# A change to a kernel

A Trainium2 kernel in raw Bass for eight cores. Each change is traced through the code before it is run; then its result is given, and at the end why.

## The inputs

The reference program's inputs, by name, type and shape, before any split over the cores:

~~~text
L0_attn_x: float32 [2, 8192, 1024]
L0_attn_Wq: float32 [1024, 1024]
L0_attn_bq: float32 [1024]
L0_attn_Wk: float32 [1024, 1024]
L0_attn_bk: float32 [1024]
L0_attn_We: float32 [16, 200, 20]
L0_attn_Wr: float32 [16, 200, 20]
L0_attn_Wc: float32 [40, 64]
L0_attn_bc: float32 [64]
L0_attn_Wo: float32 [1024, 1024]
L0_attn_bo: float32 [1024]
L0_ffn_w_gate: float32 [2816, 1024]
L0_ffn_w_up: float32 [2816, 1024]
L0_ffn_w_down: float32 [1024, 2816]
L1_attn_Wi: float32 [1024, 1024]
L1_attn_Wf: float32 [1024, 1024]
L1_attn_Wg: float32 [1024, 1024]
L1_attn_conv_i: float32 [1024, 4]
L1_attn_conv_f: float32 [1024, 4]
L1_attn_g_norm_weight: float32 [1024]
L1_attn_Wo: float32 [1024, 1024]
L1_ffn_We: float32 [8, 1024, 1024]
L1_ffn_be: float32 [8, 1024]
L1_ffn_Wg: float32 [1024, 8]
L1_ffn_bg: float32 [8]
~~~

## The kernel

This version passes the check below. Parts that the changes do not touch are left out, as marked.

~~~python
import numpy as np
import concourse.bass as bass
import concourse.mybir as mybir
from concourse.alu_op_type import AluOpType
from concourse.bass_utils import run_bass_kernel_spmd
F32 = mybir.dt.float32
BF16 = mybir.dt.bfloat16
AF = mybir.ActivationFunctionType
AX = mybir.AxisListType
ALU = AluOpType
D = 1024
KC = D // 128
H = 16
DKH = 64
LOWR = 20
LEN = 200
LEN2 = LEN - 128
IFF = 2816
ICH = IFF // 128
NEXP = 8
WARM = 128
def _split(total, step):
    out, o = [], 0
    while o < total:
        n = min(step, total - o)
        out.append((o, n))
        o += n
    return out
class P:
    pass
def build_program(T_MAIN):
    TP = WARM + T_MAIN
    NT = TP // 128
    NTM = T_MAIN // 128
    GRA = _split(TP, 512)
    GRM = _split(T_MAIN, 512)
    NSL = _split(IFF, 512)
    nc = bass.Bass("TRN2", target_bir_lowering=False)
    pin = {}
    def din(name, shape):
        pin[name] = nc.dram_tensor(name, list(shape), F32, kind="ExternalInput").ap()
# ... lines 42 to 52 left out
    yout = nc.dram_tensor("y", [T_MAIN, D], F32, kind="ExternalOutput").ap()
    s_scr = nc.dram_tensor("s_scr", [TP, D], F32, kind="Internal").ap()
    x1_scr = nc.dram_tensor("x1_scr", [TP, D], F32, kind="Internal").ap()
    s1_scr = nc.dram_tensor("s1_scr", [T_MAIN, D], F32, kind="Internal").ap()
    wgu_scr = nc.dram_tensor("wgu_scr", [2 * ICH * 128, KC * 128], BF16, kind="Internal").ap()
    wd_scr = nc.dram_tensor("wd_scr", [KC * 128, ICH * 128], BF16, kind="Internal").ap()
    groups = {}
    def alloc(group, name, shape, dtype=F32):
        g = nc.sbuf_tensor(name, list(shape), dtype)
        groups.setdefault(group, []).append(g)
        return g.__enter__()
    def free_group(group):
        for g in reversed(groups.pop(group)):
            g.__exit__(None, None, None)
    sems = {}
    def sm(name):
        if name not in sems:
            sems[name] = nc.semaphore(name).__enter__()
        return sems[name]
    def wt(e, name, v):
        if v > 0:
            e.wait_ge(sm(name), v)
    pp = [nc.psum_tensor("pp%d" % i, [128, 512], F32).__enter__() for i in range(8)]
# ... lines 76 to 85 left out
    bn6 = alloc("all", "ln_bn6", (128, 12))
    mv = alloc("all", "ln_mv", (128, 2))
    var = alloc("all", "ln_var", (128, 1))
    qb = P()
    qb.amax = alloc("B", "q_amax", (128, 64))
    qb.scale = alloc("B", "q_scale", (128, 64))
    qb.v = alloc("B", "q_v", (128, D))
    qb.f1 = alloc("B", "q_f1", (128, D))
    qb.g = alloc("B", "q_g", (128, D))
    qb.sg = alloc("B", "q_sg", (128, D), BF16)
    wst = [alloc("A", "wst%d" % i, (128, D)) for i in range(2)]
    sst = alloc("A", "sst", (128, D))
    wq_sb = alloc("A", "wq_sb", (128, KC * D), BF16)
    wk_sb = alloc("A", "wk_sb", (128, KC * D), BF16)
    wo_sb = alloc("A", "wo_sb", (128, KC * D), BF16)
    ablk = alloc("A", "ablk", (128, KC * 128), BF16)
# ... lines 102 to 105 left out
    wrl_sb = alloc("W1", "wrl_sb", (128, 2 * LOWR), BF16)
    wc_sb = alloc("W1", "wc_sb", (LOWR, 2 * DKH), BF16)
    wet_sb = alloc("W1", "wet_sb", (LOWR, 2 * DKH), BF16)
    free_group("W1")
    QA = 2048
    qa = P()
    qa.amax = alloc("Aq", "qa_amax", (128, QA // 16))
    qa.scale = alloc("Aq", "qa_scale", (128, QA // 16))
    qa.v2 = [alloc("Aq", "qa_v%d" % i, (128, QA)) for i in range(2)]
    qa.f1 = alloc("Aq", "qa_f1", (128, QA))
    qa.g = alloc("Aq", "qa_g", (128, QA))
    qa.sg2 = [alloc("Aq", "qa_sg%d" % i, (128, QA), BF16) for i in range(2)]
    wstA = [alloc("Aq", "wstA%d" % i, (128, QA)) for i in range(2)]
    wqqA = alloc("Aq", "wqqA", (128, QA), BF16)
    recst = [alloc("Aq", "recst%d" % i, (128, 1408), BF16) for i in range(2)]
    GA = 512
    xnT = alloc("A2", "xnT", (128, KC * GA), BF16)
    qnT = alloc("A2", "qnT", (128, KC * GA), BF16)
    knT = alloc("A2", "knT", (128, KC * GA), BF16)
    mT = alloc("A2", "mT", (128, KC * GA), BF16)
    qss = alloc("A2", "qss", (128, H))
# ... lines 127 to 130 left out
    qf = alloc("A2", "qf", (128, D))
# ... lines 132 to 137 left out
    xqbf = alloc("B2", "xqbf", (128, D), BF16)
    tmpf = alloc("B2", "tmpf", (128, D))
# ... lines 140 to 142 left out
    h_sl = alloc("B2", "h_sl", (128, 1024))
# ... lines 144 to 186 left out
    for src, base in (("wg_nat", 0), ("wu_nat", ICH)):
# ... lines 188 to 192 left out
    NJ = len(wjobs)
    def job_width(j):
        return 1408 if wjobs[j][0] == "wd_nat" else 2 * D
    def job_loads(j):
        return sum(1 if wjobs[i][0] == "wd_nat" else 2 for i in range(j % 2, j + 1, 2))
    def job_tx(j):
        return job_loads(j)
    def steps_at(t):
        return [s for s in (2 * t, 2 * t + 1) if s < NJ]
    steps_end = [s for s in range(2 * NT, NJ + 1)]
    def group_of(t):
        return t // 4
    def sst_loads(u):
        return 16 * (u + 1 if u < 4 else 4 + 2 * (u - 3))
    BIAS = [("bq", bq_sb, D), ("bk", bk_sb, D), ("bo", bo_sb, D), ("bgE", bg_sb, NEXP)]
    def seg(j2, c, base, w):
        return j2[:, :].rearrange("p (j c) -> p j c", c=c)[:, :, base:base + w]
    def blocks(ap, c=128):
        return ap.rearrange("p (j c) -> p j c", c=c)
    XB = [xbuf2[:, 0:D], xbuf2[:, D:2 * D], xb4ext[:, 0:D], xb4ext[:, D:2 * D]]
    XD = [xbuf2[:, 0:D], xbuf2[:, D:2 * D], xde[:, 0:D], xde[:, D:2 * D]]
    def meet(e, k, last=None):
        if last is None:
            e.drain().then_inc(sm("meet"), 1)
        e.wait_ge(sm("meet"), 5 * k)
    def sp_program(e):
# ... lines 219 to 221 left out
        for u, (nm, dst, w) in enumerate(BIAS):
            wt(e, "sst_cast", u)
            e.dma_start(out=sst[0:1, 0:w], in_=pin[nm][:]).then_inc(sm("sst_ld"), 16)
        e.dma_start(out=xg_sb[0:128, 0:D], in_=pin["xg"][0:128, :]).then_inc(sm("xg_ld"), 16)
        e.dma_start(out=xg_sb[0:LEN2, D:2 * D], in_=pin["xg"][128:LEN, :]).then_inc(sm("xg_ld"), 16)
# ... lines 227 to 230 left out
        for i in range(2 * H):
            src = pin["WeL"] if i % 2 == 0 else pin["WrL"]
            wt(e, "sst_cast", 5 + i)
            e.dma_start(out=sst[0:128, 0:LOWR], in_=src[i // 2, 0:128, :]).then_inc(sm("sst_ld"), 16)
            e.dma_start(out=sst[0:LEN2, LOWR:2 * LOWR],
                        in_=src[i // 2, 128:LEN, :]).then_inc(sm("sst_ld"), 16)
        e.wait_ge(sm("mwarm_ld"), 16)
        e.wait_ge(sm("bc_ld"), 16)
        meet(e, 1)
        def job_out(j, i, n):
            rp = j % 2
            F = D if n == 2 else 1408
            before = job_tx(j) - n + i
            e.wait_ge(sm("wqq_full"), j + 1)
            wt(e, "rec_st%d" % rp, 16 * before)
            e.dma_start_transpose(blocks(recst[rp][:, 0:F]),
                                  blocks(wqqA[:, F * i:F * (i + 1)])).then_inc(sm("rec_tx%d" % rp), 16)
        def job_outs(j):
            n = 1 if wjobs[j][0] == "wd_nat" else 2
            for i in range(n):
                job_out(j, i, n)
        for t in range(NT):
            ti, g = t % 4, group_of(t)
# ... lines 254 to 259 left out
            wt(e, "k_mm", 2 * (t - 3))
            e.dma_start_transpose(seg(xnT, GA, 128 * ti, 128), blocks(xnbf[:, :])).then_inc(sm("xnT_tx"), 16)
            e.wait_ge(sm("qn_full"), t + 1)
            wt(e, "m_mm", KC * g)
            e.dma_start_transpose(seg(qnT, GA, 128 * ti, 128), blocks(qn_bf[:, :])).then_inc(sm("qnT_tx"), 16)
            e.wait_ge(sm("kn_full"), t + 1)
            e.dma_start_transpose(seg(knT, GA, 128 * ti, 128), blocks(kn_bf[:, :])).then_inc(sm("knT_tx"), 16)
            if ti == 3 or t == NT - 1:
                for t2 in range(4 * g, t + 1):
                    e.wait_ge(sm("s_full"), t2 + 1)
                    e.dma_start(out=s_scr[128 * t2:128 * (t2 + 1), :], in_=qf[:]).then_inc(sm("s_st"), 16)
        for s in steps_end:
            job_outs(s - 1)
        e.wait_ge(sm("s_st"), 16 * NT)
        e.wait_ge(sm("rec_st0"), 16 * job_tx(NJ - 2))
        e.wait_ge(sm("rec_st1"), 16 * job_tx(NJ - 1))
        meet(e, 2)
        for dst, base, nm in ((wgT, 0, "wgT_ld"), (wuT, ICH, "wuT_ld")):
            for sl in range(ICH):
                e.dma_start(out=seg(dst, IFF, 128 * sl, 128),
                            in_=blocks(wgu_scr[128 * (base + sl):128 * (base + sl + 1), :])).then_inc(sm(nm), 16)
        for sl in range(KC):
            e.dma_start(out=seg(wdT, D, 128 * sl, 128),
                        in_=blocks(wd_scr[128 * sl:128 * (sl + 1), :])).then_inc(sm("wdT_ld"), 16)
        def hq_out(t):
            par = t % 2
            for sb in range(3):
                u = 3 * t + sb
                nblk = 8 if sb < 2 else 6
                e.wait_ge(sm("hq_full"), u + 1)
                if sb == 0:
                    wt(e, "d_mm", t - 1)
                e.dma_start_transpose(hqT[:, :].rearrange("p (j c) -> p j c", c=256)[
                    :, 8 * sb:8 * sb + nblk, 128 * par:128 * (par + 1)],
                    blocks(xqbf[:, 0:128 * nblk])).then_inc(sm("hqT_tx%d" % par), 16)
# ... lines 295 to 345 left out
    def act_program(e):
        for c in range(3 * KC):
            src = pin[("Wq", "Wk", "Wo0")[c // KC]]
            wt(e, "wst_cast", c - 1)
            e.dma_start(out=wst[c % 2][:], in_=src[128 * (c % KC):128 * (c % KC + 1), :]).then_inc(
                sm("wst_ld%d" % (c % 2)), 16)
        for i, p in ((0, 128), (1, LEN2)):
            e.wait_ge(sm("lng_var"), i + 1)
            e.activation(out=var[0:p, :], in_=var[0:p, :], func=AF.Sqrt).then_inc(sm("lng_sd"), 1)
        for i in range(2 * H):
            h, half = i // 2, i % 2
# ... lines 357 to 359 left out
            e.activation(out=wet_sb[:, DKH * half:DKH * (half + 1)], in_=pp[0][0:LOWR, 0:DKH],
                         func=AF.Copy).then_inc(sm("wet_full"), 1)
            blk = ablk if half == 0 else bblk
            j = h // 2
            e.wait_ge(sm("ab_mm"), i + 1)
            e.wait_ge(sm("fill"), 4)
            e.activation(out=blk[64 * par:64 * (par + 1), 128 * j + 64 * par:128 * j + 64 * (par + 1)],
                         in_=pp[1][64 * par:64 * (par + 1), 0:DKH], func=AF.Copy).then_inc(sm("ab_full"), 1)
        meet(e, 1)
        def job_in(j):
            par, F = j % 2, job_width(j)
            wt(e, "wsgn", j - 1)
            if wjobs[j][0] == "wd_nat":
                _, sl, half = wjobs[j]
                e.dma_start(out=wstA[par][:, 0:F],
                            in_=pin["wd_nat"][128 * sl:128 * (sl + 1), 1408 * half:1408 * (half + 1)]).then_inc(
                    sm("wstA_ld%d" % par), 16)
            else:
                src, _, sls = wjobs[j]
                for i, sl in enumerate(sls):
                    e.dma_start(out=wstA[par][:, D * i:D * (i + 1)],
                                in_=pin[src][128 * sl:128 * (sl + 1), :]).then_inc(sm("wstA_ld%d" % par), 16)
            e.wait_ge(sm("wstA_ld%d" % par), 16 * job_loads(j))
            wt(e, "wqq_full", j - 1)
            e.activation(out=qa.v2[par][:, 0:F], in_=wstA[par][:, 0:F], func=AF.Abs).then_inc(sm("wabs"), 1)
            e.activation(out=qa.sg2[par][:, 0:F], in_=wstA[par][:, 0:F], func=AF.Sign).then_inc(sm("wsgn"), 1)
        def job_store(j):
            rp = j % 2
            if wjobs[j][0] == "wd_nat":
                _, sl, half = wjobs[j]
                e.wait_ge(sm("rec_tx%d" % rp), 16 * job_tx(j))
                e.dma_start(out=wd_scr[128 * sl:128 * (sl + 1), 1408 * half:1408 * (half + 1)],
                            in_=recst[rp][:, 0:1408]).then_inc(sm("rec_st%d" % rp), 16)
            else:
                _, base, sls = wjobs[j]
                for i, sl in enumerate(sls):
                    e.wait_ge(sm("rec_tx%d" % rp), 16 * (job_tx(j) - 1 + i))
                    e.dma_start(out=wgu_scr[128 * (base + sl):128 * (base + sl + 1), :],
                                in_=recst[rp][:, 0:D]).then_inc(sm("rec_st%d" % rp), 16)
        for t in range(NT):
            ti, g = t % 4, group_of(t)
            for s in steps_at(t):
                job_in(s)
                if s > 0:
                    job_store(s - 1)
            e.wait_ge(sm("ln0_var"), t + 1)
            e.activation(out=var[:, :], in_=var[:, :], func=AF.Sqrt).then_inc(sm("ln0_sd"), 1)
            for n in range(2):
                e.wait_ge(sm("q_mm"), 2 * t + n + 1)
                if t > 0:
                    e.wait_ge(sm("kn_full"), t)
                if ti == 0 and t > 0:
                    e.wait_ge(sm("s_st"), 16 * t)
                e.activation(out=qf[:, 512 * n:512 * (n + 1)], in_=pp[n][:], func=AF.Copy).then_inc(sm("qf_full"), 1)
            e.wait_ge(sm("q_ss"), t + 1)
            e.activation(out=qrv[:], in_=qss[:], func=AF.Sqrt).then_inc(sm("q_sd"), 1)
            for n in range(2):
                e.wait_ge(sm("k_mm"), 2 * t + n + 1)
                e.wait_ge(sm("qn_full"), t + 1)
                e.activation(out=qf[:, 512 * n:512 * (n + 1)], in_=pp[2 + n][:], func=AF.Copy).then_inc(sm("kf_full"), 1)
            e.wait_ge(sm("k_ss"), t + 1)
            e.activation(out=qrv[:], in_=qss[:], func=AF.Sqrt).then_inc(sm("k_sd"), 1)
            if ti == 3 or t == NT - 1:
                for t2 in range(4 * g, t + 1):
                    for n in range(2):
# ... lines 425 to 429 left out
                        ins = e.activation(out=qf[:, 512 * n:512 * (n + 1)], in_=pp[5 + n][:], func=AF.Copy)
                        if n == 1:
                            ins.then_inc(sm("s_full"), 1)
                        else:
                            ins.then_inc(sm("s_half"), 1)
        for s in steps_end:
            if s < NJ:
                job_in(s)
            job_store(s - 1)
        meet(e, 2)
        def gu_out(t):
            for sb in range(3):
                sls = NSL[2 * sb:2 * sb + 2]
                u = 3 * t + sb
                for si, (so, sn) in enumerate(sls):
                    e.wait_ge(sm("gu_mm"), u + 1)
                    if u > 0:
                        e.wait_ge(sm("hv"), u)
                        e.wait_ge(sm("hs"), u)
                    e.activation(out=h_sl[:, 512 * si:512 * si + sn], in_=pp[si][:, 0:sn],
                                 func=AF.Silu).then_inc(sm("h_silu"), 1)
                w = sum(sn for _, sn in sls)
                e.wait_ge(sm("h_full"), 2 * (u + 1))
                wt(e, "q_done", 1 + t + 1 + u if t < NT - 1 else NT + u)
                e.activation(out=qb.v[:, 0:w], in_=h_sl[:, 0:w], func=AF.Abs).then_inc(sm("hv"), 1)
                e.activation(out=qb.sg[:, 0:w], in_=h_sl[:, 0:w], func=AF.Sign).then_inc(sm("hs"), 1)
        def d_out(t):
            for n in range(2):
                e.wait_ge(sm("d_mm"), t + 1)
                if t > 0:
                    e.wait_ge(sm("x1_mul"), t)
                e.activation(out=g_t[:, 512 * n:512 * (n + 1)], in_=pp[6 + n][:], func=AF.Silu).then_inc(sm("g_full"), 1)
        for t in range(NT):
            e.wait_ge(sm("xn32_full"), t + 1)
            if t > 0:
                e.wait_ge(sm("q_done"), t + 3 * max(t - 1, 0))
            e.activation(out=qb.v[:, :], in_=tmpf[:], func=AF.Abs).then_inc(sm("xv"), 1)
            e.activation(out=qb.sg[:, :], in_=tmpf[:], func=AF.Sign).then_inc(sm("xs"), 1)
            if t >= 1:
                gu_out(t - 1)
            if t >= 2:
                d_out(t - 2)
        gu_out(NT - 1)
        d_out(NT - 2)
# ... lines 474 to 485 left out
        for t in range(NT):
            e.wait_ge(sm("ln1_var"), t + 1)
            e.activation(out=var[:, :], in_=var[:, :], func=AF.Sqrt).then_inc(sm("ln1_sd"), 1)
        for tm in range(NTM):
            zs = z_sb[:, NEXP * tm:NEXP * (tm + 1)]
            e.wait_ge(sm("z_mm"), tm + 1)
            e.activation(out=zs, in_=pp[3][:, 0:NEXP], func=AF.Copy).then_inc(sm("z_full"), 1)
            e.wait_ge(sm("znm"), tm + 1)
            e.wait_ge(sm("alp_ge"), tm + 1)
            e.activation(out=zscr[:], in_=zs, func=AF.Exp, bias=znm[:, 0:1], scale=1.0).then_inc(sm("z_exp"), 1)
            e.wait_ge(sm("zdf"), tm + 1)
            e.activation(out=zm2[:], in_=zm2[:], func=AF.Exp).then_inc(sm("z_exp2"), 1)
        def wim_ld(m, wi):
            c = 3 * m + wi
            src = pin[("Wi", "Wf", "Wgr")[wi]][:, 128 * m:128 * (m + 1)].rearrange("(a p) c -> p a c", p=128)
            if c < 2:
                e.wait_ge(sm("wg1_cast"), KC - 1 + c)
            else:
                e.wait_ge(sm("wim_cast"), c - 1)
            e.dma_start(out=blocks(wstC[c % 2][:, :]), in_=src).then_inc(sm("wstC_ld%d" % (c % 2)), 16)
        for m in range(KC):
            for wi in range(3):
# ... lines 508 to 543 left out
    def dve_program(e):
# ... lines 545 to 549 left out
        for u, (nm, dst, w) in enumerate(BIAS):
# ... lines 551 to 556 left out
        e.wait_ge(sm("sst_ld"), sst_loads(4))
        e.tensor_copy(out=wc_sb[:], in_=sst[0:LOWR, 0:2 * DKH]).then_inc(sm("sst_cast"), 1)
        stat = [0]
        def ln_stats(x, p, slot, nm, i):
            a, b = ln_ab[0:p, 2 * slot:2 * slot + 1], ln_ab[0:p, 2 * slot + 1:2 * slot + 2]
            e.bn_stats(out=bn6[0:p, 0:6], in_=x[:, 0:512]).then_inc(sm("ln_bn"), 1)
            e.bn_stats(out=bn6[0:p, 6:12], in_=x[:, 512:D]).then_inc(sm("ln_bn"), 1)
            stat[0] += 1
            e.wait_ge(sm("ln_bn"), 2 * stat[0])
            e.bn_aggr(out=mv[0:p, :], in_=bn6[0:p, 0:12]).then_inc(sm("ln_mv"), 1)
            e.wait_ge(sm("ln_mv"), stat[0])
            e.tensor_scalar(out=var[0:p, :], in0=mv[0:p, 1:2], scalar1=1e-5, scalar2=None,
                            op0=ALU.add).then_inc(sm(nm + "_var"), 1)
            e.wait_ge(sm(nm + "_sd"), i + 1)
            e.reciprocal(out=a, in_=var[0:p, :]).then_inc(sm("ln_a"), 1)
            e.wait_ge(sm("ln_a"), stat[0])
            e.scalar_tensor_tensor(out=b, in0=mv[0:p, 0:1], scalar=-1.0, in1=a,
                                   op0=ALU.mult, op1=ALU.mult).then_inc(sm("ln_b"), 1)
            e.wait_ge(sm("ln_b"), stat[0])
            return a, b
        for i, p in ((0, 128), (1, LEN2)):
# ... lines 578 to 580 left out
            e.tensor_scalar(out=xng_sb[0:p, D * i:D * (i + 1)], in0=x, scalar1=a, scalar2=b,
                            op0=ALU.mult, op1=ALU.add).then_inc(sm("xng_full"), 1)
        for i in range(2 * H):
            dst = wel_sb if i % 2 == 0 else wrl_sb
            e.wait_ge(sm("sst_ld"), sst_loads(5 + i))
            wt(e, "we_mm", i - 1)
            e.tensor_copy(out=dst[:], in_=sst[0:128, 0:2 * LOWR]).then_inc(sm("sst_cast"), 1)
        meet(e, 1)
        step = [0]
        def inc(ins):
            ins.then_inc(sm("q_step"), 1)
            step[0] += 1
        def quant(q, v, sg, out, F, done):
            nb = F // 16
            v3 = blocks(v, 16)
            inc(e.tensor_reduce(out=q.amax[:, 0:nb], in_=v3, axis=AX.X, op=ALU.max))
            e.wait_ge(sm("q_step"), step[0])
            inc(e.tensor_scalar(out=q.scale[:, 0:nb], in0=q.amax[:, 0:nb], scalar1=1.0 / 6.0, scalar2=1e-12,
                                op0=ALU.mult, op1=ALU.max))
            e.wait_ge(sm("q_step"), step[0])
            inc(e.reciprocal(out=q.amax[:, 0:nb], in_=q.scale[:, 0:nb]))
            e.wait_ge(sm("q_step"), step[0])
            inc(e.tensor_tensor(out=v3, in0=v3, in1=q.amax[:, 0:nb].unsqueeze(2).broadcast_to([128, nb, 16]),
                                op=ALU.mult))
            e.wait_ge(sm("q_step"), step[0])
            inc(e.tensor_scalar(out=q.g[:, 0:F], in0=v, scalar1=5.0, scalar2=2.0, op0=ALU.is_gt, op1=ALU.mult))
            for thr in (2.5, 3.5):
                e.wait_ge(sm("q_step"), step[0])
                inc(e.scalar_tensor_tensor(out=q.g[:, 0:F], in0=v, scalar=thr, in1=q.g[:, 0:F],
                                           op0=ALU.is_gt, op1=ALU.add))
            inc(e.tensor_scalar(out=q.f1[:, 0:F], in0=v, scalar1=0.25, scalar2=None, op0=ALU.is_gt))
            for thr in (0.75, 1.25, 1.75):
                e.wait_ge(sm("q_step"), step[0])
                inc(e.scalar_tensor_tensor(out=q.f1[:, 0:F], in0=v, scalar=thr, in1=q.f1[:, 0:F],
                                           op0=ALU.is_gt, op1=ALU.add))
            e.wait_ge(sm("q_step"), step[0])
            inc(e.scalar_tensor_tensor(out=q.g[:, 0:F], in0=q.f1[:, 0:F], scalar=0.5, in1=q.g[:, 0:F],
                                       op0=ALU.mult, op1=ALU.add))
            e.wait_ge(sm("q_step"), step[0])
            inc(e.tensor_tensor(out=q.g[:, 0:F], in0=q.g[:, 0:F], in1=sg, op=ALU.mult))
            e.wait_ge(sm("q_step"), step[0])
            e.tensor_tensor(out=blocks(out, 16), in0=blocks(q.g[:, 0:F], 16),
                            in1=q.scale[:, 0:nb].unsqueeze(2).broadcast_to([128, nb, 16]),
                            op=ALU.mult).then_inc(sm(done), 1)
        def job_quant(j):
            par, F = j % 2, job_width(j)
            e.wait_ge(sm("wabs"), j + 1)
            e.wait_ge(sm("wsgn"), j + 1)
            for rp in range(2):
                if j - 1 - rp >= 0:
                    jj = j - 1 - rp
                    e.wait_ge(sm("rec_tx%d" % (jj % 2)), 16 * job_tx(jj))
            quant(qa, qa.v2[par][:, 0:F], qa.sg2[par][:, 0:F], wqqA[:, 0:F], F, "wqq_full")
        def l2norm(t, dst, nm, full):
            inc(e.tensor_tensor(out=qb.v[:], in0=qf[:], in1=qf[:], op=ALU.mult))
            e.wait_ge(sm("q_step"), step[0])
            if nm == "k":
                e.wait_ge(sm("q_sd"), t + 1)
            e.tensor_reduce(out=qss[:], in_=blocks(qb.v[:, :], DKH), axis=AX.X, op=ALU.add).then_inc(sm(nm + "_ss"), 1)
            e.wait_ge(sm(nm + "_sd"), t + 1)
            inc(e.tensor_scalar(out=qrv[:], in0=qrv[:], scalar1=1e-12, scalar2=None, op0=ALU.max))
            e.wait_ge(sm("q_step"), step[0])
            inc(e.reciprocal(out=qrv[:], in_=qrv[:]))
            e.wait_ge(sm("q_step"), step[0])
            wt(e, nm + "nT_tx", 16 * t)
            e.tensor_tensor(out=blocks(dst[:, :], DKH), in0=blocks(qf[:, :], DKH),
                            in1=qrv[:, :].unsqueeze(2).broadcast_to([128, H, DKH]),
                            op=ALU.mult).then_inc(sm(full), 1)
        for t in range(NT):
            ti, g = t % 4, group_of(t)
            for s in steps_at(t):
                if s > 0:
                    job_quant(s - 1)
            e.wait_ge(sm("x_ld%d" % (t % 2)), 16 * (t // 2 + 1))
            a, b = ln_stats(XB[t % 2], 128, t, "ln0", t)
            wt(e, "xnT_tx", 16 * t)
            e.tensor_scalar(out=xnbf[:], in0=XB[t % 2], scalar1=a, scalar2=b,
                            op0=ALU.mult, op1=ALU.add).then_inc(sm("xnbf_full"), 1)
            e.wait_ge(sm("qf_full"), 2 * (t + 1))
            l2norm(t, qn_bf, "q", "qn_full")
            e.wait_ge(sm("kf_full"), 2 * (t + 1))
            l2norm(t, kn_bf, "k", "kn_full")
            if ti == 3 or t == NT - 1:
                gn = 128 * (ti + 1)
                for jj in range(KC):
                    e.wait_ge(sm("m_mm"), KC * g + jj + 1)
                    if g > 0:
                        e.wait_ge(sm("s_mm"), 8 * g)
                    e.tensor_scalar(out=mT[:, GA * jj:GA * jj + gn], in0=pp[4][:, 0:gn], scalar1=bc_sb[:, 0:1],
                                    scalar2=None, op0=ALU.add).then_inc(sm("mT_full"), 1)
        for s in steps_end:
            job_quant(s - 1)
        meet(e, 2)
        def gu_quant(t):
            for sb in range(3):
                sls = NSL[2 * sb:2 * sb + 2]
                u = 3 * t + sb
                w = sum(sn for _, sn in sls)
                for si, (so, sn) in enumerate(sls):
                    e.wait_ge(sm("h_silu"), 2 * u + si + 1)
                    e.tensor_tensor(out=h_sl[:, 512 * si:512 * si + sn], in0=h_sl[:, 512 * si:512 * si + sn],
                                    in1=pp[2 + si][:, 0:sn], op=ALU.mult).then_inc(sm("h_full"), 1)
                e.wait_ge(sm("hv"), u + 1)
                e.wait_ge(sm("hs"), u + 1)
                nx = min(t + 2, NT)
                for par in range(2):
                    e.wait_ge(sm("xqT_tx%d" % par), 16 * ((nx + 1 - par) // 2))
                if sb > 0:
                    e.wait_ge(sm("hqT_tx%d" % (t % 2)), 16 * (3 * (t // 2) + sb))
                elif t > 0:
                    e.wait_ge(sm("hqT_tx%d" % ((t - 1) % 2)), 16 * 3 * ((t - 1) // 2 + 1))
                quant(qb, qb.v[:, 0:w], qb.sg[:, 0:w], xqbf[:, 0:w], w, "hq_full")
                e.wait_ge(sm("hq_full"), u + 1)
                e.sem_inc(sm("q_done"), 1)
        for t in range(NT):
            e.wait_ge(sm("xb_ld%d" % (t % 4)), 16 * (t // 4 + 1))
            if t > 0:
                e.wait_ge(sm("xs"), t)
            e.tensor_scalar(out=tmpf[:], in0=XB[t % 4], scalar1=ln_ab[:, 2 * t:2 * t + 1],
                            scalar2=ln_ab[:, 2 * t + 1:2 * t + 2], op0=ALU.mult, op1=ALU.add).then_inc(sm("xn32_full"), 1)
            e.wait_ge(sm("xv"), t + 1)
            e.wait_ge(sm("xs"), t + 1)
            if t >= 2:
                e.wait_ge(sm("hqT_tx%d" % (t % 2)), 16 * 3 * ((t - 2) // 2 + 1))
            elif t == 1:
                e.wait_ge(sm("xqT_tx0"), 16)
            quant(qb, qb.v[:, :], qb.sg[:, :], xqbf[:, :], D, "xq_full")
            e.wait_ge(sm("xq_full"), t + 1)
            e.sem_inc(sm("q_done"), 1)
            if t >= 1:
                gu_quant(t - 1)
        gu_quant(NT - 1)
        meet(e, 3)
        for c in range(KC):
            e.wait_ge(sm("wstC_ld%d" % (c % 2)), 16 * (c // 2 + 1))
# ... lines 716 to 719 left out
        for t in range(NT):
# ... lines 721 to 723 left out
            e.tensor_scalar(out=xnbf_c[:], in0=XB[t % 2], scalar1=a, scalar2=b,
                            op0=ALU.mult, op1=ALU.add).then_inc(sm("xnc_full"), 1)
        for tm in range(NTM):
            zs = z_sb[:, NEXP * tm:NEXP * (tm + 1)]
# ... lines 728 to 731 left out
            inc(e.tensor_reduce(out=zm1[:], in_=zs, axis=AX.X, op=ALU.max))
            e.wait_ge(sm("q_step"), step[0])
            inc(e.tensor_scalar(out=zscr[:], in0=zs, scalar1=zm1[:, 0:1], scalar2=-1e30,
                                op0=ALU.is_ge, op1=ALU.mult))
            e.wait_ge(sm("q_step"), step[0])
            inc(e.tensor_tensor(out=zscr[:], in0=zscr[:], in1=zs, op=ALU.add))
            e.wait_ge(sm("q_step"), step[0])
            inc(e.tensor_reduce(out=zm2[:], in_=zscr[:], axis=AX.X, op=ALU.max))
            e.wait_ge(sm("q_step"), step[0])
            e.tensor_scalar(out=als, in0=zs, scalar1=zm2[:, 0:1], scalar2=None, op0=ALU.is_ge).then_inc(sm("alp_ge"), 1)
            e.tensor_scalar(out=znm[:], in0=zm1[:], scalar1=-1.0, scalar2=None, op0=ALU.mult).then_inc(sm("znm"), 1)
            e.tensor_tensor(out=zm2[:], in0=zm2[:], in1=zm1[:], op=ALU.subtract).then_inc(sm("zdf"), 1)
            e.wait_ge(sm("z_exp2"), tm + 1)
            inc(e.tensor_scalar(out=zm2[:], in0=zm2[:], scalar1=1.0, scalar2=None, op0=ALU.add))
            e.wait_ge(sm("q_step"), step[0])
            inc(e.reciprocal(out=zm2[:], in_=zm2[:]))
            e.wait_ge(sm("z_exp"), tm + 1)
            e.wait_ge(sm("alp_ge"), tm + 1)
            inc(e.tensor_tensor(out=als, in0=als, in1=zscr[:], op=ALU.mult))
            e.wait_ge(sm("q_step"), step[0])
            e.tensor_scalar_mul(out=als, in0=als, scalar1=zm2[:, 0:1]).then_inc(sm("alpha"), 1)
        e.memset(sqacc[:], 0.0).then_inc(sm("sq_zero"), 1)
# ... lines 754 to 895 left out
        def proj(out, bias, lhs, w, n, done):
            e.matmul(out[:], ones1[:], bias[0:1, 512 * n:512 * (n + 1)], start=True, stop=False)
            for k in range(KC):
                ins = e.matmul(out[:], lhs(k), w[:, D * k + 512 * n:D * k + 512 * (n + 1)],
                               start=False, stop=(k == KC - 1))
            ins.then_inc(sm(done), 1)
# ... lines 902 to 904 left out
            def xl(k):
                return xnT[:, GA * k + 128 * ti:GA * k + 128 * (ti + 1)]
# ... lines 907 to 925 left out
                    def ml(k):
                        return mT[:, GA * k + 128 * tj:GA * k + 128 * (tj + 1)]
# ... lines 928 to 950 left out
        def down(t):
            par = t % 2
            e.wait_ge(sm("hqT_tx%d" % par), 16 * 3 * (t // 2 + 1))
            e.wait_ge(sm("wdT_ld"), 16 * KC)
            wt(e, "g_full", 2 * t)
            for k in range(ICH):
                for n in range(2):
                    ins = e.matmul(pp[6 + n][:], hqT[:, 256 * k + 128 * par:256 * k + 128 * (par + 1)],
                                   wdT[:, D * k + 512 * n:D * k + 512 * (n + 1)],
                                   start=(k == 0), stop=(k == ICH - 1))
            ins.then_inc(sm("d_mm"), 1)
# ... lines 962 to 1039 left out
def _host_stage(inputs, T_MAIN, L):
    x = np.asarray(inputs["L0_attn_x"], dtype=np.float32)
    B = x.shape[0]
    idx = np.linspace(0.0, L - 1, LEN).astype(np.int32)
    def chan(a, w):
        return np.ascontiguousarray(a.reshape(KC, 128, w).transpose(1, 0, 2).reshape(128, KC * w))
    f32 = {k: np.asarray(v, np.float32) for k, v in inputs.items()}
    shared = {
# ... lines 1048 to 1051 left out
        "bc": np.tile(f32["L0_attn_bc"], 2).reshape(128, 1),
# ... lines 1053 to 1076 left out
def kernel(**inputs):
    T_MAIN, L = 2048, 8192
    in_maps, B, per_b = _host_stage(inputs, T_MAIN, L)
    nc = build_program(T_MAIN)
    res = run_bass_kernel_spmd(nc, in_maps, core_ids=list(range(B * per_b)))
    shards = [np.asarray(r["y"]) for r in res.results]
    return np.stack([np.concatenate(shards[b * per_b:(b + 1) * per_b], axis=0)
                     for b in range(B)], axis=0)
~~~

## The check

Each version is built for the chip and then run in the instruction-level simulator with its race detector on. The run must end, and the outputs must be finite and agree with the reference within bounds. A version can fail by a data race, a semaphore race, a deadlock, NaN or inf, wrong values, a read of memory that it has not written, or a refusal by the build. The simulator fills memory that was never written with NaN and refuses most reads of bytes that still belong to an earlier tile. The race detector takes semaphore waits and drains, with what follows from them, as order. Queue order serves between TensorE's matmuls and transposes, except in the row-tile case below; on another engine it does not order a compute instruction's write after an earlier compute instruction's read, whatever the distance. It also counts as data races, when nothing orders them, two engines on one PSUM bank and 32-partition quadrant, reads included; two matmuls from different row tiles of one tiling mode into one bank and quadrant; and two Pool instructions in which different Q7 cores both read or both write the same 16 partitions, the cores being counted from each operand's start partition. A wait on an engine's compute instruction covers its earlier compute instructions. Most reads of SBUF or PSUM bytes last written under another tensor's name are refused, padding included.

## Change 1, to the kernel above

~~~diff
--- before.py
+++ after.py
@@ -19,6 +19,9 @@
 ICH = IFF // 128
 NEXP = 8
 WARM = 128
+SIXTH = float(np.float32(1.0 / 6.0) * np.float32(1.0 + 2.0 ** -22))
+BIGK = 2.0 ** 22
+BIGMIN = 1.2 * 2.0 ** 22
 def _split(total, step):
     out, o = [], 0
     while o < total:
@@ -89,10 +92,10 @@
     qb = P()
     qb.amax = alloc("B", "q_amax", (128, 64))
     qb.scale = alloc("B", "q_scale", (128, 64))
-    qb.v = alloc("B", "q_v", (128, D))
-    qb.f1 = alloc("B", "q_f1", (128, D))
-    qb.g = alloc("B", "q_g", (128, D))
-    qb.sg = alloc("B", "q_sg", (128, D), BF16)
+    qb.xn = alloc("B", "q_xn", (128, D))
+    qb.t = alloc("B", "q_t", (128, D))
+    qb.big = alloc("B", "q_big", (128, D), BF16)
+    qb.nr = alloc("B", "q_nr", (128, D), BF16)
     wst = [alloc("A", "wst%d" % i, (128, D)) for i in range(2)]
     sst = alloc("A", "sst", (128, D))
     wq_sb = alloc("A", "wq_sb", (128, KC * D), BF16)
@@ -109,15 +112,19 @@
     free_group("W1")
     QA = 2048
     qa = P()
-    qa.amax = alloc("Aq", "qa_amax", (128, QA // 16))
-    qa.scale = alloc("Aq", "qa_scale", (128, QA // 16))
-    qa.v2 = [alloc("Aq", "qa_v%d" % i, (128, QA)) for i in range(2)]
-    qa.f1 = alloc("Aq", "qa_f1", (128, QA))
-    qa.g = alloc("Aq", "qa_g", (128, QA))
-    qa.sg2 = [alloc("Aq", "qa_sg%d" % i, (128, QA), BF16) for i in range(2)]
+    qa2 = []
+    for i in range(2):
+        qa = P()
+        qa.amax = alloc("Aq", "qa_amax%d" % i, (128, QA // 16))
+        qa.scale = alloc("Aq", "qa_scale%d" % i, (128, QA // 16))
+        qa.xn = alloc("Aq", "qa_xn%d" % i, (128, QA))
+        qa.big = alloc("Aq", "qa_big%d" % i, (128, QA), BF16)
+        qa2.append(qa)
+    qa_t = alloc("Aq", "qa_t", (128, QA))
+    qa_nr = alloc("Aq", "qa_nr", (128, QA), BF16)
     wstA = [alloc("Aq", "wstA%d" % i, (128, QA)) for i in range(2)]
-    wqqA = alloc("Aq", "wqqA", (128, QA), BF16)
-    recst = [alloc("Aq", "recst%d" % i, (128, 1408), BF16) for i in range(2)]
+    wqqA = [alloc("Aq", "wqqA%d" % i, (128, QA), BF16) for i in range(2)]
+    recst = [alloc("Aq", "recst%d" % i, (128, QA), BF16) for i in range(2)]
     GA = 512
     xnT = alloc("A2", "xnT", (128, KC * GA), BF16)
     qnT = alloc("A2", "qnT", (128, KC * GA), BF16)
@@ -240,11 +247,10 @@
         def job_out(j, i, n):
             rp = j % 2
             F = D if n == 2 else 1408
-            before = job_tx(j) - n + i
             e.wait_ge(sm("wqq_full"), j + 1)
-            wt(e, "rec_st%d" % rp, 16 * before)
-            e.dma_start_transpose(blocks(recst[rp][:, 0:F]),
-                                  blocks(wqqA[:, F * i:F * (i + 1)])).then_inc(sm("rec_tx%d" % rp), 16)
+            wt(e, "rec_st%d" % rp, 16 * (job_tx(j) - n))
+            e.dma_start_transpose(blocks(recst[rp][:, F * i:F * (i + 1)]),
+                                  blocks(wqqA[rp][:, F * i:F * (i + 1)])).then_inc(sm("rec_tx%d" % rp), 16)
         def job_outs(j):
             n = 1 if wjobs[j][0] == "wd_nat" else 2
             for i in range(n):
@@ -366,9 +372,9 @@
             e.activation(out=blk[64 * par:64 * (par + 1), 128 * j + 64 * par:128 * j + 64 * (par + 1)],
                          in_=pp[1][64 * par:64 * (par + 1), 0:DKH], func=AF.Copy).then_inc(sm("ab_full"), 1)
         meet(e, 1)
-        def job_in(j):
+        def job_load(j):
             par, F = j % 2, job_width(j)
-            wt(e, "wsgn", j - 1)
+            wt(e, "w_norm", j - 1)
             if wjobs[j][0] == "wd_nat":
                 _, sl, half = wjobs[j]
                 e.dma_start(out=wstA[par][:, 0:F],
@@ -379,10 +385,12 @@
                 for i, sl in enumerate(sls):
                     e.dma_start(out=wstA[par][:, D * i:D * (i + 1)],
                                 in_=pin[src][128 * sl:128 * (sl + 1), :]).then_inc(sm("wstA_ld%d" % par), 16)
-            e.wait_ge(sm("wstA_ld%d" % par), 16 * job_loads(j))
+        def job_big(j):
+            par, F = j % 2, job_width(j)
+            e.wait_ge(sm("w_norm"), j + 1)
             wt(e, "wqq_full", j - 1)
-            e.activation(out=qa.v2[par][:, 0:F], in_=wstA[par][:, 0:F], func=AF.Abs).then_inc(sm("wabs"), 1)
-            e.activation(out=qa.sg2[par][:, 0:F], in_=wstA[par][:, 0:F], func=AF.Sign).then_inc(sm("wsgn"), 1)
+            e.activation(out=qa2[par].big[:, 0:F], in_=qa2[par].xn[:, 0:F], func=AF.Abs,
+                         scale=BIGK).then_inc(sm("w_big"), 1)
         def job_store(j):
             rp = j % 2
             if wjobs[j][0] == "wd_nat":
@@ -393,15 +401,22 @@
             else:
                 _, base, sls = wjobs[j]
                 for i, sl in enumerate(sls):
-                    e.wait_ge(sm("rec_tx%d" % rp), 16 * (job_tx(j) - 1 + i))
+                    e.wait_ge(sm("rec_tx%d" % rp), 16 * job_tx(j))
                     e.dma_start(out=wgu_scr[128 * (base + sl):128 * (base + sl + 1), :],
-                                in_=recst[rp][:, 0:D]).then_inc(sm("rec_st%d" % rp), 16)
+                                in_=recst[rp][:, D * i:D * (i + 1)]).then_inc(sm("rec_st%d" % rp), 16)
+        def job_step(s):
+            if s < NJ:
+                job_big(s)
+            if s + 2 < NJ:
+                job_load(s + 2)
+            if s >= 2:
+                job_store(s - 2)
+        job_load(0)
+        job_load(1)
         for t in range(NT):
             ti, g = t % 4, group_of(t)
             for s in steps_at(t):
-                job_in(s)
-                if s > 0:
-                    job_store(s - 1)
+                job_step(s)
             e.wait_ge(sm("ln0_var"), t + 1)
             e.activation(out=var[:, :], in_=var[:, :], func=AF.Sqrt).then_inc(sm("ln0_sd"), 1)
             for n in range(2):
@@ -433,9 +448,8 @@
                         else:
                             ins.then_inc(sm("s_half"), 1)
         for s in steps_end:
-            if s < NJ:
-                job_in(s)
-            job_store(s - 1)
+            job_step(s)
+        job_store(NJ - 1)
         meet(e, 2)
         def gu_out(t):
             for sb in range(3):
@@ -444,15 +458,13 @@
                 for si, (so, sn) in enumerate(sls):
                     e.wait_ge(sm("gu_mm"), u + 1)
                     if u > 0:
-                        e.wait_ge(sm("hv"), u)
-                        e.wait_ge(sm("hs"), u)
+                        e.wait_ge(sm("h_norm"), 2 * u)
                     e.activation(out=h_sl[:, 512 * si:512 * si + sn], in_=pp[si][:, 0:sn],
                                  func=AF.Silu).then_inc(sm("h_silu"), 1)
-                w = sum(sn for _, sn in sls)
-                e.wait_ge(sm("h_full"), 2 * (u + 1))
-                wt(e, "q_done", 1 + t + 1 + u if t < NT - 1 else NT + u)
-                e.activation(out=qb.v[:, 0:w], in_=h_sl[:, 0:w], func=AF.Abs).then_inc(sm("hv"), 1)
-                e.activation(out=qb.sg[:, 0:w], in_=h_sl[:, 0:w], func=AF.Sign).then_inc(sm("hs"), 1)
+                for si, (so, sn) in enumerate(sls):
+                    e.wait_ge(sm("h_norm"), 2 * u + si + 1)
+                    e.activation(out=qb.big[:, 512 * si:512 * si + sn], in_=qb.xn[:, 512 * si:512 * si + sn],
+                                 func=AF.Abs, scale=BIGK).then_inc(sm("h_big"), 1)
         def d_out(t):
             for n in range(2):
                 e.wait_ge(sm("d_mm"), t + 1)
@@ -460,11 +472,10 @@
                     e.wait_ge(sm("x1_mul"), t)
                 e.activation(out=g_t[:, 512 * n:512 * (n + 1)], in_=pp[6 + n][:], func=AF.Silu).then_inc(sm("g_full"), 1)
         for t in range(NT):
-            e.wait_ge(sm("xn32_full"), t + 1)
-            if t > 0:
-                e.wait_ge(sm("q_done"), t + 3 * max(t - 1, 0))
-            e.activation(out=qb.v[:, :], in_=tmpf[:], func=AF.Abs).then_inc(sm("xv"), 1)
-            e.activation(out=qb.sg[:, :], in_=tmpf[:], func=AF.Sign).then_inc(sm("xs"), 1)
+            for si in range(2):
+                e.wait_ge(sm("x_norm"), 2 * t + si + 1)
+                e.activation(out=qb.big[:, 512 * si:512 * (si + 1)], in_=qb.xn[:, 512 * si:512 * (si + 1)],
+                             func=AF.Abs, scale=BIGK).then_inc(sm("x_big"), 1)
             if t >= 1:
                 gu_out(t - 1)
             if t >= 2:
@@ -590,53 +601,56 @@
         def inc(ins):
             ins.then_inc(sm("q_step"), 1)
             step[0] += 1
-        def quant(q, v, sg, out, F, done):
-            nb = F // 16
-            v3 = blocks(v, 16)
-            inc(e.tensor_reduce(out=q.amax[:, 0:nb], in_=v3, axis=AX.X, op=ALU.max))
-            e.wait_ge(sm("q_step"), step[0])
-            inc(e.tensor_scalar(out=q.scale[:, 0:nb], in0=q.amax[:, 0:nb], scalar1=1.0 / 6.0, scalar2=1e-12,
-                                op0=ALU.mult, op1=ALU.max))
-            e.wait_ge(sm("q_step"), step[0])
-            inc(e.reciprocal(out=q.amax[:, 0:nb], in_=q.scale[:, 0:nb]))
-            e.wait_ge(sm("q_step"), step[0])
-            inc(e.tensor_tensor(out=v3, in0=v3, in1=q.amax[:, 0:nb].unsqueeze(2).broadcast_to([128, nb, 16]),
-                                op=ALU.mult))
-            e.wait_ge(sm("q_step"), step[0])
-            inc(e.tensor_scalar(out=q.g[:, 0:F], in0=v, scalar1=5.0, scalar2=2.0, op0=ALU.is_gt, op1=ALU.mult))
-            for thr in (2.5, 3.5):
-                e.wait_ge(sm("q_step"), step[0])
-                inc(e.scalar_tensor_tensor(out=q.g[:, 0:F], in0=v, scalar=thr, in1=q.g[:, 0:F],
-                                           op0=ALU.is_gt, op1=ALU.add))
-            inc(e.tensor_scalar(out=q.f1[:, 0:F], in0=v, scalar1=0.25, scalar2=None, op0=ALU.is_gt))
-            for thr in (0.75, 1.25, 1.75):
-                e.wait_ge(sm("q_step"), step[0])
-                inc(e.scalar_tensor_tensor(out=q.f1[:, 0:F], in0=v, scalar=thr, in1=q.f1[:, 0:F],
-                                           op0=ALU.is_gt, op1=ALU.add))
-            e.wait_ge(sm("q_step"), step[0])
-            inc(e.scalar_tensor_tensor(out=q.g[:, 0:F], in0=q.f1[:, 0:F], scalar=0.5, in1=q.g[:, 0:F],
-                                       op0=ALU.mult, op1=ALU.add))
-            e.wait_ge(sm("q_step"), step[0])
-            inc(e.tensor_tensor(out=q.g[:, 0:F], in0=q.g[:, 0:F], in1=sg, op=ALU.mult))
-            e.wait_ge(sm("q_step"), step[0])
-            e.tensor_tensor(out=blocks(out, 16), in0=blocks(q.g[:, 0:F], 16),
-                            in1=q.scale[:, 0:nb].unsqueeze(2).broadcast_to([128, nb, 16]),
-                            op=ALU.mult).then_inc(sm(done), 1)
-        def job_quant(j):
+        def quant_norm(q, src, parts, done):
+            for o, n in parts:
+                inc(e.tensor_reduce(out=q.amax[:, o // 16:(o + n) // 16], in_=blocks(src[:, o:o + n], 16), axis=AX.X,
+                                    op=ALU.max, apply_absolute_value=True))
+            F = parts[-1][0] + parts[-1][1]
+            e.wait_ge(sm("q_step"), step[0])
+            inc(e.tensor_scalar(out=q.scale[:, 0:F // 16], in0=q.amax[:, 0:F // 16], scalar1=-SIXTH, scalar2=-1e-12,
+                                op0=ALU.mult, op1=ALU.min))
+            e.wait_ge(sm("q_step"), step[0])
+            inc(e.reciprocal(out=q.amax[:, 0:F // 16], in_=q.scale[:, 0:F // 16]))
+            e.wait_ge(sm("q_step"), step[0])
+            for o, n in parts:
+                e.tensor_tensor(out=blocks(q.xn[:, o:o + n], 16), in0=blocks(src[:, o:o + n], 16),
+                                in1=q.amax[:, o // 16:(o + n) // 16].unsqueeze(2).broadcast_to([128, n // 16, 16]),
+                                op=ALU.mult).then_inc(sm(done), 1)
+        def quant_round(q, t, nr, out, parts, big, first, done):
+            for i, (o, n) in enumerate(parts):
+                e.wait_ge(sm(big), first + i + 1)
+                inc(e.scalar_tensor_tensor(out=t[:, o:o + n], in0=q.big[:, o:o + n], scalar=BIGMIN,
+                                           in1=q.xn[:, o:o + n], op0=ALU.max, op1=ALU.subtract))
+            for i, (o, n) in enumerate(parts):
+                e.wait_ge(sm("q_step"), step[0] - len(parts) + 1)
+                inc(e.scalar_tensor_tensor(out=nr[:, o:o + n], in0=q.big[:, o:o + n], scalar=BIGMIN,
+                                           in1=t[:, o:o + n], op0=ALU.max, op1=ALU.subtract))
+            for i, (o, n) in enumerate(parts):
+                e.wait_ge(sm("q_step"), step[0] - len(parts) + i + 1)
+                ins = e.tensor_tensor(out=blocks(out[:, o:o + n], 16), in0=blocks(nr[:, o:o + n], 16),
+                                      in1=q.scale[:, o // 16:(o + n) // 16].unsqueeze(2).broadcast_to([128, n // 16, 16]),
+                                      op=ALU.mult)
+            ins.then_inc(sm(done), 1)
+        def job_norm(j):
             par, F = j % 2, job_width(j)
-            e.wait_ge(sm("wabs"), j + 1)
-            e.wait_ge(sm("wsgn"), j + 1)
-            for rp in range(2):
-                if j - 1 - rp >= 0:
-                    jj = j - 1 - rp
-                    e.wait_ge(sm("rec_tx%d" % (jj % 2)), 16 * job_tx(jj))
-            quant(qa, qa.v2[par][:, 0:F], qa.sg2[par][:, 0:F], wqqA[:, 0:F], F, "wqq_full")
+            e.wait_ge(sm("wstA_ld%d" % par), 16 * job_loads(j))
+            quant_norm(qa2[par], wstA[par], [(0, F)], "w_norm")
+        def job_round(j):
+            par, F = j % 2, job_width(j)
+            if j >= 2:
+                e.wait_ge(sm("rec_tx%d" % par), 16 * job_tx(j - 2))
+            quant_round(qa2[par], qa_t, qa_nr, wqqA[par], [(0, F)], "w_big", j, "wqq_full")
+        def job_step(s):
+            if s < NJ:
+                job_norm(s)
+            if s > 0:
+                job_round(s - 1)
         def l2norm(t, dst, nm, full):
-            inc(e.tensor_tensor(out=qb.v[:], in0=qf[:], in1=qf[:], op=ALU.mult))
+            inc(e.tensor_tensor(out=qb.t[:], in0=qf[:], in1=qf[:], op=ALU.mult))
             e.wait_ge(sm("q_step"), step[0])
             if nm == "k":
                 e.wait_ge(sm("q_sd"), t + 1)
-            e.tensor_reduce(out=qss[:], in_=blocks(qb.v[:, :], DKH), axis=AX.X, op=ALU.add).then_inc(sm(nm + "_ss"), 1)
+            e.tensor_reduce(out=qss[:], in_=blocks(qb.t[:, :], DKH), axis=AX.X, op=ALU.add).then_inc(sm(nm + "_ss"), 1)
             e.wait_ge(sm(nm + "_sd"), t + 1)
             inc(e.tensor_scalar(out=qrv[:], in0=qrv[:], scalar1=1e-12, scalar2=None, op0=ALU.max))
             e.wait_ge(sm("q_step"), step[0])
@@ -649,8 +663,7 @@
         for t in range(NT):
             ti, g = t % 4, group_of(t)
             for s in steps_at(t):
-                if s > 0:
-                    job_quant(s - 1)
+                job_step(s)
             e.wait_ge(sm("x_ld%d" % (t % 2)), 16 * (t // 2 + 1))
             a, b = ln_stats(XB[t % 2], 128, t, "ln0", t)
             wt(e, "xnT_tx", 16 * t)
@@ -669,19 +682,19 @@
                     e.tensor_scalar(out=mT[:, GA * jj:GA * jj + gn], in0=pp[4][:, 0:gn], scalar1=bc_sb[:, 0:1],
                                     scalar2=None, op0=ALU.add).then_inc(sm("mT_full"), 1)
         for s in steps_end:
-            job_quant(s - 1)
+            job_step(s)
         meet(e, 2)
         def gu_quant(t):
             for sb in range(3):
                 sls = NSL[2 * sb:2 * sb + 2]
                 u = 3 * t + sb
-                w = sum(sn for _, sn in sls)
                 for si, (so, sn) in enumerate(sls):
                     e.wait_ge(sm("h_silu"), 2 * u + si + 1)
                     e.tensor_tensor(out=h_sl[:, 512 * si:512 * si + sn], in0=h_sl[:, 512 * si:512 * si + sn],
                                     in1=pp[2 + si][:, 0:sn], op=ALU.mult).then_inc(sm("h_full"), 1)
-                e.wait_ge(sm("hv"), u + 1)
-                e.wait_ge(sm("hs"), u + 1)
+                e.wait_ge(sm("h_full"), 2 * (u + 1))
+                parts = [(512 * si, sn) for si, (so, sn) in enumerate(sls)]
+                quant_norm(qb, h_sl, parts, "h_norm")
                 nx = min(t + 2, NT)
                 for par in range(2):
                     e.wait_ge(sm("xqT_tx%d" % par), 16 * ((nx + 1 - par) // 2))
@@ -689,24 +702,19 @@
                     e.wait_ge(sm("hqT_tx%d" % (t % 2)), 16 * (3 * (t // 2) + sb))
                 elif t > 0:
                     e.wait_ge(sm("hqT_tx%d" % ((t - 1) % 2)), 16 * 3 * ((t - 1) // 2 + 1))
-                quant(qb, qb.v[:, 0:w], qb.sg[:, 0:w], xqbf[:, 0:w], w, "hq_full")
-                e.wait_ge(sm("hq_full"), u + 1)
-                e.sem_inc(sm("q_done"), 1)
+                quant_round(qb, qb.t, qb.nr, xqbf, parts, "h_big", 2 * u, "hq_full")
         for t in range(NT):
             e.wait_ge(sm("xb_ld%d" % (t % 4)), 16 * (t // 4 + 1))
-            if t > 0:
-                e.wait_ge(sm("xs"), t)
             e.tensor_scalar(out=tmpf[:], in0=XB[t % 4], scalar1=ln_ab[:, 2 * t:2 * t + 1],
                             scalar2=ln_ab[:, 2 * t + 1:2 * t + 2], op0=ALU.mult, op1=ALU.add).then_inc(sm("xn32_full"), 1)
-            e.wait_ge(sm("xv"), t + 1)
-            e.wait_ge(sm("xs"), t + 1)
+            e.wait_ge(sm("xn32_full"), t + 1)
+            parts = [(0, 512), (512, 512)]
+            quant_norm(qb, tmpf, parts, "x_norm")
             if t >= 2:
                 e.wait_ge(sm("hqT_tx%d" % (t % 2)), 16 * 3 * ((t - 2) // 2 + 1))
             elif t == 1:
                 e.wait_ge(sm("xqT_tx0"), 16)
-            quant(qb, qb.v[:, :], qb.sg[:, :], xqbf[:, :], D, "xq_full")
-            e.wait_ge(sm("xq_full"), t + 1)
-            e.sem_inc(sm("q_done"), 1)
+            quant_round(qb, qb.t, qb.nr, xqbf, parts, "x_big", 2 * t, "xq_full")
             if t >= 1:
                 gu_quant(t - 1)
         gu_quant(NT - 1)
~~~

### Trace

1. The diff in order.
 - Constants `SIXTH`, `BIGK`, `BIGMIN` are added.
 - Group B: `q_v`, `q_f1`, `q_g`, `q_sg` become `q_xn`, `q_t` (fp32), `q_big`, `q_nr` (BF16).
 - Group Aq: per-parity `amax`, `scale`, `xn`, `big` (`qa2`); shared `qa_t`, `qa_nr`; `wqqA` doubled; `recst` widened to 2048.
 - SP `job_out`: per-parity `wqqA[rp]`, halves of `recst`, a new `rec_st` wait.
 - ACT: `job_in` splits into `job_load` and `job_big`; `job_store` waits for the whole job; `job_step` stores two steps late.
 - ACT phase B: `big` is made in parts from `qb.xn` on `x_norm`/`h_norm`, counted by `x_big`/`h_big`.
 - DVE: `quant` becomes `quant_norm` and `quant_round`; `l2norm` uses `qb.t`; the `xs`, `xv`, `hv`, `hs`, `q_done`, `wabs`, `wsgn` traffic goes.

2. Space. Old Aq: 1024 + 16384 + 8192 + 8192 + 8192 + 16384 + 4096 + 5632 = 68096 bytes. New Aq: 2048 + 16384 + 8192 + 8192 + 4096 + 16384 + 8192 + 8192 = 71680. Group B changes from 14336 to 12288 in the replaced tiles. Phase A grows by 1536 bytes net. Several allocations are in left-out lines, so the total cannot be formed; the growth is small.

3. Arithmetic. Does the rounding trick give the old grid? `scale` is min(-amax·SIXTH, -1e-12), so xn = -x/s with |xn| at most 6. `big` is bf16(|xn|·2^22), and the floor 1.2·2^22 = 5033164.8 becomes 5033165.0 as an fp32 immediate; the Trainium skill gives fp32 immediates and fp32 compute on VectorE. For |xn| below 2 the base lies in [2^22, 2^23), spacing 0.5. From 2 to 4 the spacing is 1, from 4 to 6 it is 2: the old levels 0, .5, 1, 1.5, 2, 3, 4, 6. `t` = base + x/s, rounded; `nr` = base - t = -round(x/s), exact in BF16; times the negative scale gives the right sign. Where BF16 lifts 3.995 to base 2^24, t on either side still rounds to 4. Only exact ties can differ. A zero block gives scale -1e-12 and a finite reciprocal, so no inf.

4. Operands. `func=AF.Abs, scale=BIGK` is |2^22·xn|, since ACTIVATE scales before the function. The reduce, with absolute value, reads fp32 SBUF; no new operand is in PSUM, and all start at partition 0. `parts` for sb = 2 are (0,512), (512,256), and 512/16 = 32, 768/16 = 48 index the 64-wide `amax`.

5. `quant_norm`, same-engine hazards. Can the reduce overwrite `amax` while the previous multiply reads it? The previous `quant_round` waited on `big`, and ACT made `big` only after that multiply's `done` increment. `scale` is rewritten after `e.wait_ge(sm("q_step"), step[0])` on the reduce, which covers the earlier stage-three reader. `xn` is rewritten after the same waits, and its ACT reader is covered by the earlier `big` wait.

6. `quant_round` counts with two parts, S before it. Stage one reaches S+2. Stage two, i=0: wait S+2-2+1 = S+1; after its increment, i=1: S+3-1 = S+2. Stage three: step is S+4, so waits are S+3 and S+4. Each names its own part's producer. With one part they reduce to S+1 and S+2. Could stage two overwrite `nr` under the previous stage three? The S+1 wait is on a later DVE instruction and covers it. `t` is rewritten after the previous stage three waited for every stage-two reader. Only the last output increments `done`, and it covers the earlier part.

7. Jobs, taking `job_norm` for j = 0, 1, 2. ACT issues loads 0 and 1 after `meet(e, 1)`, so no W1 reader is left. DVE norm(0) waits for its loads and raises `w_norm` to 1; ACT big(0) passes, then load(2) waits for `w_norm` 1, after both reads of `wstA[0]`. DVE step 1: norm(1), then round(0) on `w_big` 1. Step 2: norm(2) reuses `qa2[0]`, whose users round(0) and big(0) are covered by step 5. big(2) waits `wqq_full` 1, so round(0) has finished with `big`.

8. `wqqA` and `recst`. round(j) waits `rec_tx%par` at 16·job_tx(j-2) before writing `wqqA[par]`. `job_out` waits `rec_st` at 16·(job_tx(j)-n), every earlier store of that parity. Two transposes of one job then share a semaphore in flight; could a store pass on a mixed count? It now waits 16·job_tx(j), the full sum. The halves are 0:1024 and 1024:2048; a wd job uses 0:1408. Both transposes are issued from SP, one stream.

9. Progress. At step s ACT needs w_norm(s) from DVE step s, round(s-2) from DVE step s-1, and transposes of s-2, due from SP step s-1. DVE round(s-1) needs big(s-1) and the transposes of s-3. SP's job s-1 needs stores of s-3, made at ACT step s-1. All edges run forward. SP's in-loop call sites (within 254 to 259) are left out. With NT = 17 and, by the printed shapes, NJ = 38, `steps_end` is 34..38: ACT step 38 stores 36, then `job_store(NJ - 1)` stores 37, and SP's final `rec_st` waits can be met.

10. Phase B, removed waits. `tmpf` is rewritten at t+1 with `xs` gone. Its only printed readers are now DVE's norm, and round(t) waited `x_big` 2t+2, hence `x_norm` 2t+2. ACT writes `h_sl` for u after `h_norm` 2u, past every read of u-1. ACT rewrites `qb.big` after a norm increment issued behind the previous round, which covers both DVE readers. First trip u=0: `h_big` 1 and 2; middle u=5: 11 and 12; last u=50: 101 and 102.

11. `xqbf` and order. The `xqT_tx` and `hqT_tx` waits still precede the write of `out`; moving them behind the norm delays nothing ACT needs. ACT's order x(t), h(t-1) matches DVE's. The left-out `gate_up`, `pool_program` and SP lines might name a removed semaphore or buffer; nothing printed does.

12. `l2norm` squares into `qb.t`; its reader is covered by the `_sd` wait before the next square, and `meet(e, 2)` separates it from phase B.

13. Weighing: no fault is found. The riskiest new access is round(j) overwriting `wqqA[par]` while SP's transposes read it, closed by `e.wait_ge(sm("rec_tx%d" % par), 16 * job_tx(j - 2))`. Remaining doubt lies in left-out lines and the unseen space total. The forecast is a pass.

Verdict before the run: it passes the check (chance of passing: 86 in 100).

### Result

The version passed the check. It also gave the right result on a Trainium2 chip.

## Why change 1 passed

A near version failed with a semaphore race:

~~~text
SemaphoreRace: Activation (I-1274) waits for semaphore $116 rec_tx1 >= 16, which can be met by SP (I-173) (incremented it to 16) and also by SP (I-175) (incremented it to 32): on hardware the wait may pass after either.
~~~

From that version to this one:

~~~diff
--- before.py
+++ after.py
@@ -402,5 +402,5 @@
                 _, base, sls = wjobs[j]
                 for i, sl in enumerate(sls):
-                    e.wait_ge(sm("rec_tx%d" % rp), 16 * (job_tx(j) - 1 + i))
+                    e.wait_ge(sm("rec_tx%d" % rp), 16 * job_tx(j))
                     e.dma_start(out=wgu_scr[128 * (base + sl):128 * (base + sl + 1), :],
                                 in_=recst[rp][:, D * i:D * (i + 1)]).then_inc(sm("rec_st%d" % rp), 16)
~~~

The tightest place is `job_store`. The change lets SP issue both transposes of a two-slice job back to back: `job_out` now waits only `16 * (job_tx(j) - n)`, that is, for stores of earlier jobs of that parity. The kernel before it waited `16 * before`, with `before = job_tx(j) - n + i`, so the second transpose could not be issued until the first slice had been stored. That protected the old count `16 * (job_tx(j) - 1 + i)`.

The near version kept this count. For j = 1, `job_tx(1)` is 2, so the first store waits `rec_tx1 >= 16`. The message names exactly this wait and two SP increments, to 16 and to 32, that can meet it. The DMA page gives the rule: with two DMAs in flight on one semaphore, an intermediate count does not say whose bytes have landed.

Here both stores wait `16 * job_tx(j)`, here 32, which needs every increment of both transposes. They land in separate halves of `recst`, and the next job of that parity is held by `rec_st`, so no later increment can stand in. For this version the simulator pass and the correct chip result are shown; for the near version only the simulator's refusal is shown, and on a chip a store of stale bytes is likely possible.

The trace in hindsight. The forecast was right. Step 8 decided it: it saw two transposes in flight on one semaphore and closed that with the wait on the full sum.

Step 3 is false in "Only exact ties can differ": `SIXTH` enlarges the scale by a factor of about 1 + 2^-22, so values within rounding of a threshold can also change level. These numbers recount correctly: 71680 bytes, the `q_step` counts, steps 34..38 and `h_big` 102.

Step 13 ranks `wqqA[par]` as riskiest; the near run points to the store of `recst`.

Step 9 rested on left-out lines for SP's in-loop calls and the list behind NJ, steps 2 and 11 on unseen allocations and readers. The pass settles the doubts about space, removed names and progress.

To carry over. When a change lets two DMAs on one semaphore be in flight together, recheck every consumer that waits for a count between them: unless something else orders the consumer after one of them, such a count can be met by either, while the full sum shows that both have landed.
